# A change to a kernel

A Trainium2 kernel in raw Bass. Each change is traced through the code before it is run; then its result is given, and at the end why.

## The inputs

The reference program's inputs, by name, type and shape:

~~~text
L0_attn_x: float32 [8, 512, 128]
L0_attn_Wq: float32 [128, 128]
L0_attn_bq: float32 [128]
L0_attn_Wk: float32 [128, 128]
L0_attn_bk: float32 [128]
L0_attn_Wv: float32 [128, 128]
L0_attn_bv: float32 [128]
L0_attn_gamma: float32 [128]
L0_attn_beta: float32 [128]
L0_ffn_ln_scale: float32 [128]
L0_ffn_ln_bias: float32 [128]
L0_ffn_attn_w: float32 [128, 128]
L0_ffn_attn_b: float32 [128]
L0_ffn_gate_w: float32 [8, 128]
L0_ffn_w1: float32 [8, 128, 512]
L0_ffn_b1: float32 [8, 512]
L0_ffn_w2: float32 [8, 512, 128]
L0_ffn_b2: float32 [8, 128]
L0_ffn_next_w: float32 [128, 128]
L0_ffn_next_b: float32 [128]
~~~

## The kernel

This version passes the check below. Parts that the changes do not touch are left out, as marked.

~~~python
from contextlib import ExitStack
import concourse.bass as bass
from concourse import mybir
F32 = mybir.dt.float32
BF16 = mybir.dt.bfloat16
I32 = mybir.dt.int32
ALU = mybir.AluOpType
ACT = mybir.ActivationFunctionType
AX = mybir.AxisListType
P = 128
B, T, C = 8, 512, 128
HEADS, DH = 16, 8
E, HID = 8, 512
MB = 2
NT = B * T // P
TB = T // P
STEPS = B // MB
MT = NT // MB
GROUPS = ((0, 2 * TB), (2 * TB, NT - 2 * TB))
EC = T // 2
HC = HID // P
G = 4
NG = HEADS // G
PARTS = 3
VW = DH + 1
SPLIT = PARTS * PARTS * DH
MROW = SPLIT
COPIES = (PARTS, 2 * PARTS - 1)
BIG = 2.0 ** 100
SCALE = float(DH) ** -0.5
RSQRT_SEED = 0x5F3759DF
TOP12 = -4096
class Tokens:
    def __init__(self, eng):
        self.eng, self.counts = eng, {}
    def next(self, sem, n=1):
        key = id(sem)
        count = self.counts.get(key, (sem, 0))[1] + n
        self.counts[key] = (sem, count)
        return count
    def settle(self):
        for sem, count in self.counts.values():
            self.eng.sem_inc(sem, -count)
        self.counts = {}
def rsqrt_newton(link, dve, y, t, a, steps):
    link(dve.tensor_scalar(t.bitcast(I32), a.bitcast(I32), 1, None, ALU.logical_shift_right))
    link(dve.tensor_scalar(y.bitcast(I32), t.bitcast(I32), -1, RSQRT_SEED, ALU.mult, ALU.add))
    for _ in range(steps):
        link(dve.tensor_tensor(t, y, y, ALU.mult))
        link(dve.tensor_tensor(t, t, a, ALU.mult))
        link(dve.tensor_scalar(t, t, -0.5, 1.5, ALU.mult, ALU.add))
        link(dve.tensor_tensor(y, y, t, ALU.mult))
def row_sum(link, dve, total, s16, s8, s4, s2, src):
    add = dve.tensor_tensor
    link(dve.tensor_reduce(s16, src.rearrange("p n (k l) -> p n l k", l=16), AX.X, ALU.add))
    v = s16.rearrange("p n (a b l) -> p n a b l", a=2, b=2)
    link(add(s8, v[:, :, :, 0, :], v[:, :, :, 1, :], ALU.add))
    link(add(s4, s8[:, :, 0, :], s8[:, :, 1, :], ALU.add))
    v = s4.rearrange("p n (a b) -> p n a b", b=2)
    link(add(s2, v[:, :, :, 0], v[:, :, :, 1], ALU.add))
    link(add(total, s2[:, :, 0], s2[:, :, 1], ALU.add))
def build(nc, x, wq, wk, wv, wattn, wnext, w1, w2, cols, rows, out):
    with ExitStack() as ctx:
        build_program(nc, ctx, x, wq, wk, wv, wattn, wnext, w1, w2, cols, rows, out)
def build_program(nc, ctx, x, wq, wk, wv, wattn, wnext, w1, w2, cols, rows, out):
    def sb(name, shape, dt=F32, where=ctx):
        return where.enter_context(nc.sbuf_tensor(name, shape, dt))
    def sem(name):
        return ctx.enter_context(nc.semaphore(name))
    x_tiles = x.rearrange("b (n p) c -> p (b n) c", p=P)
    out_tiles = out.rearrange("b (n p) c -> p (b n) c", p=P)
    q_dram = nc.dram_tensor("q_scratch", (B, PARTS, DH, HEADS, T), BF16, kind="Internal").ap()
    k_dram = nc.dram_tensor("k_scratch", (B, 2 * PARTS - 1, DH, HEADS, T), BF16, kind="Internal").ap()
    mask_dram = nc.dram_tensor("mask_scratch", (NT, P), BF16, kind="Internal").ap()
    x_all = sb("x_all", [P, NT, C])
    xn_all = sb("xn_all", [P, NT, C])
    gate_all = sb("gate_all", [P, NT, C])
    v_all = sb("v_all", [P, NT, HEADS * VW])
    zero_all = sb("zero_all", [P, NT])
    live_all = sb("live_all", [P, NT])
# ... lines 81 to 86 left out
    STACK = MROW + 1 + PARTS
    UNIT_DMAS = 16 * (2 * PARTS + 1)
    w1_room, w2_room = sb("w1_room", [P, E * HID]), sb("w2_room", [P, E * HC * C])
    assert NG * G * T == 2 * E * HID == 2 * E * HC * C
    w1_sb = w1_room[:, :].rearrange("p (e h) -> p e h", e=E)
    w2_sb = w2_room[:, :].rearrange("p (e j d) -> p e j d", e=E, j=HC)
    def stack_of(room):
        return room[:, :].bitcast(BF16).rearrange("p (g h t) -> p g h t", g=NG, h=G)
    qx, kx = [stack_of(w1_room)], [stack_of(w2_room)]
    stack_in = [[sem(f"stack_in{par}_{g}") for g in range(NG)] for par in range(2)]
    ones_in = [sem("ones_in_even"), sem("ones_in_odd")]
    banks = ctx.enter_context(nc.psum_tensor("banks", [P, 8, 512], F32))
    def load_queries(sp, b, par, g):
        src = q_dram[bass.ds(b, 1), :, :, G * g:G * g + G, :].rearrange("b p d h t -> (b p d) (h t)")
        for r in range(PARTS):
            sp.dma_start(qx[par][PARTS * DH * r:PARTS * DH * (r + 1), g].rearrange("p h t -> p (h t)"),
                         src).then_inc(stack_in[par][g], 16)
    def load_keys(sp, b, par, g):
        for r in range(PARTS):
            src = k_dram[bass.ds(b, 1), r:r + PARTS, :, G * g:G * g + G, :].rearrange("b p d h t -> (b p d) (h t)")
            sp.dma_start(kx[par][PARTS * DH * r:PARTS * DH * (r + 1), g].rearrange("p h t -> p (h t)"),
                         src).then_inc(stack_in[par][g], 16)
    def load_mask(sp, b, par, g):
        src = mask_dram[bass.ds(b * TB, TB), :].rearrange("n t -> (n t)")
        sp.dma_start(kx[par][MROW:MROW + 1, g],
                     src.unsqueeze(0).unsqueeze(0).broadcast_to([1, G, T])).then_inc(stack_in[par][g], 16)
    def load_ones(sp, par):
        sp.dma_start(qx[par][MROW:MROW + 1].rearrange("p g h t -> p (g h) t"),
                     ones_b[0:1, :].unsqueeze(1).broadcast_to([1, HEADS, T])).then_inc(ones_in[par], 16)
        sp.dma_start(kx[par][MROW + 1:STACK].rearrange("p g h t -> p (g h) t"),
                     ones_b[:, :].unsqueeze(1).broadcast_to([PARTS, HEADS, T])).then_inc(ones_in[par], 16)
    with ExitStack() as one:
        def s1(name, shape, dt=F32):
            return sb(name, shape, dt, one)
        wq_sb, wk_sb, wv_sb = s1("wq_sb", [P, C]), s1("wk_sb", [P, C]), s1("wv_sb", [P, C])
        wattn_sb, wnext_sb = s1("wattn_sb", [P, C]), s1("wnext_sb", [P, C])
# ... lines 123 to 139 left out
        xn_st = s1("xn_st", [P, STEPS, TB, C])
# ... lines 141 to 154 left out
        TRX, TRL, QB, KB, VB, XB, H0B = range(7)
        x_in = [sem(f"x_in{k}") for k in range(len(GROUPS))]
        rows_in, bias_ready = sem("rows_in"), sem("bias_ready")
        pool_self = sem("pool_self")
# ... lines 159 to 161 left out
        xn_ready, sums_ready = sem("xn_ready"), sem("sums_ready")
        xl_ready, xn_kept = sem("xl_ready"), [sem(f"xn_kept{n}") for n in range(STEPS)]
        keep_ready = sem("keep_ready")
        norm_free = sem("norm_free")
# ... lines 166 to 179 left out
        with nc.Block() as block:
            @block.sync
            def _(sp):
                for k, (t0, n) in enumerate(GROUPS):
                    sp.dma_start(x_all[:, t0:t0 + n, :], x_tiles[:, t0:t0 + n, :]).then_inc(x_in[k], 16)
                    if k == 0:
                        sp.dma_start(rows_sb[:, :, :],
                                     rows.unsqueeze(0).broadcast_to([P, 4, C])).then_inc(rows_in, 16)
                    if k == 1:
                        for dst, src in ((wq_sb, wq), (wk_sb, wk), (wattn_sb, wattn), (wv_sb, wv), (wnext_sb, wnext)):
                            sp.dma_start(dst[:, :], src).then_inc(w_in, 16)
                        sp.dma_start(cols_sb[:, :], cols).then_inc(w_in, 16)
                sp.dma_start(w1_sb, w1.rearrange("e d h -> d e h")).then_inc(w_ffn_in, 16)
                sp.dma_start(w2_sb.rearrange("p e j d -> p (e j) d"),
                             w2.rearrange("e (j p) d -> p (e j) d", p=P)).then_inc(w_ffn_in, 16)
                with sp.Fori(0, MB) as m:
                    tok = Tokens(sp)
                    for n in range(STEPS):
                        sp.wait_ge(keep_ready, tok.next(keep_ready))
                        sp.dma_start(xn_all[:, bass.ds(m * MT + TB * n, TB), :], xn_st[:, n]).then_inc(xn_kept[n], 16)
                        for o in range(2):
                            sp.wait_ge(low_ready, tok.next(low_ready))
                            for k in range(COPIES[o]):
                                dst = (q_dram, k_dram)[o][bass.ds(m * STEPS + n, 1), k].rearrange("b d h t -> (b h) d t")
                                sp.dma_start(dst, parts[:, o, k % PARTS, :]).then_inc(parts_out[o], 16)
                    tok.settle()
                sp.wait_ge(w1_done, MB * STEPS)
                load_queries(sp, 0, 0, 0)
                load_queries(sp, 0, 0, 1)
                sp.wait_ge(w2_done, MB * STEPS)
                load_keys(sp, 0, 0, 0)
                load_ones(sp, 0)
                load_keys(sp, 0, 0, 1)
                sp.wait_ge(mask_out, 16)
                load_mask(sp, 0, 0, 0)
                load_mask(sp, 0, 0, 1)
            @block.gpsimd
            def _(pool):
                pool.memset(ident[:, :], 0.0).then_inc(blank, 1)
                pool.memset(ident_b[:, :], 0.0).then_inc(blank, 1)
                pool.memset(causal[:, :], 0.0).then_inc(blank, 1)
                pool.memset(causalT[:, :], 0.0).then_inc(blank, 1)
                pool.memset(ones_p[:, :], 1.0).then_inc(blank, 1)
                pool.memset(ones_b[:, :], 1.0).then_inc(blank, 1)
                pool.memset(bias_rows[:, :, :], 0.0).then_inc(blank, 1)
                pool.wait_ge(blank, 7)
                for t in (ident, ident_b):
                    pool.affine_select(out=t[:, :], in_=t[:, :], compare_op=ALU.not_equal, fill=1.0, base=0,
                                       pattern=[[-1, P]], channel_multiplier=1).then_inc(blank, 1)
                pool.affine_select(out=causal[:, :], in_=causal[:, :], compare_op=ALU.is_ge, fill=-BIG, base=0,
                                   pattern=[[-1, P]], channel_multiplier=1).then_inc(blank, 1)
                pool.affine_select(out=causalT[:, :], in_=causalT[:, :], compare_op=ALU.is_ge, fill=-BIG, base=0,
                                   pattern=[[1, P]], channel_multiplier=-1).then_inc(blank, 1)
                pool.memset(v_all[:, :, :], 1.0).then_inc(blank, 1)
                pool.wait_ge(blank, 12)
                pool.sem_inc(consts, 2)
                pool.sem_inc(gate_done, 1)
                chain = [0]
                def link(ins):
                    chain[0] += 1
                    ins.then_inc(pool_self, 1)
                    pool.wait_ge(pool_self, chain[0])
                pool.wait_ge(rows_in, 16)
                both = rows_sb[:, 0:2, :]
                link(pool.tensor_copy(bias_part[:, 0], both))
                link(pool.tensor_tensor(bias_rest[:, :, :], both, bias_part[:, 0], ALU.subtract))
                link(pool.tensor_copy(bias_part[:, 1], bias_rest[:, :, :]))
                link(pool.tensor_tensor(bias_part[:, 2], bias_rest[:, :, :], bias_part[:, 1], ALU.subtract))
                for p in range(PARTS):
                    on_p = slice(32 * p, 32 * p + 1)
                    link(pool.tensor_copy(bias_rows[on_p, :, :], bias_part[on_p, p]))
                pool.sem_inc(bias_ready, 1)
                pool.sem_inc(blank, -12)
            @block.vector
            def _(dve):
                chain = [0]
                def link(ins):
                    chain[0] += 1
                    ins.then_inc(dve_self, 1)
                    dve.wait_ge(dve_self, chain[0])
# ... lines 260 to 293 left out
                def quotients(m, n):
# ... lines 295 to 299 left out
                    if m > 0:
                        dve.wait_ge(norm_free, n + 1)
                        dve.wait_ge(xn_kept[n], 16)
                    for in0, by, in1, op, dst in (
                            (qhi, sh, cu, ALU.subtract, wu), (qlo, sh, wu, ALU.add, wu),
# ... lines 305 to 312 left out
                    dve.sem_inc(keep_ready, 1)
                def second_roots(group):
                    at = slice(group[0], group[0] + group[1])
                    link(dve.tensor_scalar(v2[:, at], var[:, at], 1.0 / C, None, ALU.mult))
                    link(tt(v2[:, at], v2[:, at], r[:, at], ALU.mult))
                    link(tt(v2[:, at], v2[:, at], r[:, at], ALU.mult))
                    link(dve.tensor_scalar(v2[:, at], v2[:, at], 1e-5, None, ALU.add))
                    rsqrt_newton(link, dve, y2[:, at], t[:, at], v2[:, at], 3)
                def sums(m, n):
                    tiles = slice(m * MT + TB * n, m * MT + TB * n + TB)
                    row_sum(link, dve, rem[:, tiles], s16[:, tiles, :], s8[:, tiles, :, :], s4[:, tiles, :],
                            s2[:, tiles, :], xn_st[:, n])
                    link(dve.scalar_tensor_tensor(out=norm2[:, n, 1], in0=rem[:, tiles], scalar=-1.0 / C,
                                                  in1=y2[:, tiles], op0=ALU.mult, op1=ALU.mult))
                    link(dve.tensor_copy(norm2[:, n, 0], y2[:, tiles]))
                    dve.sem_inc(sums_ready, 1)
                    link(dve.tensor_scalar(zero_all[:, tiles], rem[:, tiles], 0.0, None, ALU.is_equal))
                def rests(tok):
                    for o in range(2):
                        dve.wait_ge(split_ready, tok.next(split_ready))
                        link(tt(rest[:, o, :], full[:, o, :], parts[:, o, 0, :], ALU.subtract))
                        dve.sem_inc(rest_ready, 1)
                def lows(tok):
                    for o in range(2):
                        dve.wait_ge(mid_ready, tok.next(mid_ready))
                        link(tt(parts[:, o, 2, :], rest[:, o, :], parts[:, o, 1, :], ALU.subtract))
                        dve.sem_inc(low_ready, 1)
                def gate(tok, i):
                    dve.wait_ge(tah_ready, tok.next(tah_ready))
                    link(dve.scalar_tensor_tensor(out=gate_all[:, TB * i:TB * i + TB, :].rearrange("p n c -> p (n c)"),
                                                  in0=tah[:, :], scalar=1.0, in1=gel[:, :],
                                                  op0=ALU.add, op1=ALU.mult))
                    dve.sem_inc(gate_done, 1)
                tok = Tokens(dve)
                dve.wait_ge(x_in[0], 16)
                variances(GROUPS[0])
                roots(GROUPS[0])
                quotients(0, 0)
                second_roots(GROUPS[0])
                sums(0, 0)
                quotients(0, 1)
                sums(0, 1)
                dve.wait_ge(x_in[1], 16)
                rests(tok)
                variances(GROUPS[1])
                lows(tok)
                roots(GROUPS[1])
                for i in range(2, MB * STEPS):
                    quotients(i // STEPS, i % STEPS)
                    rests(tok)
                    if i == 2:
                        second_roots(GROUPS[1])
                    sums(i // STEPS, i % STEPS)
                    gate(tok, i - 2)
                    lows(tok)
                dve.sem_inc(xn_ready, 1)
                dve.sem_inc(sums_ready, 1)
                link(dve.tensor_scalar(live_all[:, :], zero_all[:, :], -1.0, 1.0, ALU.mult, ALU.add))
                dve.tensor_scalar(mask_b[:, :], zero_all[:, :], -BIG, None, ALU.mult).then_inc(mask_ready, 1)
                rests(tok)
                gate(tok, MB * STEPS - 2)
                lows(tok)
                gate(tok, MB * STEPS - 1)
                tok.settle()
            @block.scalar
            def _(act):
                act.wait_ge(w_in, 16 * 6)
                act.wait_ge(consts, 1)
                act.sem_inc(vb_free, 1)
                act.sem_inc(parts_out[0], 16 * COPIES[0])
                act.sem_inc(parts_out[1], 16 * COPIES[1])
                def second_norm(tok, n):
                    act.wait_ge(sums_ready, tok.next(sums_ready))
                    for k in range(TB):
                        ins = act.activation(xl_st[:, n, k, :], xn_st[:, n, k, :], ACT.Identity,
                                             bias=norm2[:, n, 1, k:k + 1], scale=norm2[:, n, 0, k:k + 1])
                    ins.then_inc(xl_ready, 1)
                def norm_out(tok, n):
                    act.wait_ge(trx_done, tok.next(trx_done))
                    act.activation(xnT[:, n % 2, :], banks[:, TRX, :], ACT.Copy).then_inc(xnT_ready, 1)
                def second_out(tok):
                    act.wait_ge(trl_done, tok.next(trl_done))
                    act.activation(xlT[:, :], banks[:, TRL, :], ACT.Identity, bias=ln_bias,
                                   scale=ln_scale).then_inc(xlT_ready, 1)
                def product_out(tok):
                    act.wait_ge(xa_done, tok.next(xa_done))
                    act.activation(xaT[:, :], banks[:, XB, :], ACT.Identity, bias=attn_b).then_inc(xaT_ready, 1)
                def gelu_out(tok):
                    act.wait_ge(next_done, tok.next(next_done))
                    act.wait_ge(gate_done, tok.next(gate_done))
                    act.activation(gel[:, :], banks[:, VB, :], ACT.Gelu).then_inc(act_self, 1)
                    act.wait_ge(act_self, tok.next(act_self))
                    act.sem_inc(vb_free, 1)
                    product_out(tok)
                    act.activation(tah[:, :], gel[:, :], ACT.Tanh, scale=0.5).then_inc(tah_ready, 1)
                tok = Tokens(act)
                norm_out(tok, 0)
                second_norm(tok, 0)
                second_out(tok)
                product_out(tok)
                tok.settle()
                with act.Fori(0, MB) as m:
                    tok = Tokens(act)
                    for n in range(STEPS):
                        for o, bias, done in ((0, bq, q_done), (1, bk, k_done)):
                            act.wait_ge(done, tok.next(done))
                            act.wait_ge(parts_out[o], tok.next(parts_out[o], 16 * COPIES[o]))
                            act.activation(full[:, o, :], banks[:, QB + o, :], ACT.Relu, bias=bias)
                            act.activation(parts[:, o, 0, :], banks[:, QB + o, :], ACT.Relu,
                                           bias=bias).then_inc(split_ready, 1)
                        act.wait_ge(v_done, tok.next(v_done))
                        at = bass.ds(m * (STEPS * TB) + n * TB, TB)
                        act.activation(v_all[:, at, :].rearrange("p n (h w) -> p n h w", w=VW)[:, :, :, 0:DH],
                                       banks[:, VB, :].rearrange("p (n h d) -> p n h d", n=TB, d=DH),
                                       ACT.Relu).then_inc(vb_free, 1)
                        for h in range(2):
                            bank = H0B if h == 0 else QB
                            for j in range(HC):
                                if j % 2 == 0:
                                    act.wait_ge(h_done, tok.next(h_done))
                                ins = act.activation(hid[:, h, j, :],
                                                     banks[:, bank + j // 2, EC * (j % 2):EC * (j % 2) + EC],
                                                     ACT.Gelu, bias=b1[2 * n + h][j])
                            ins.then_inc(hid_ready, 1)
                            act.wait_ge(rest_ready, tok.next(rest_ready))
                            act.activation(parts[:, h, 1, :], rest[:, h, :], ACT.Copy).then_inc(mid_ready, 1)
                        second_norm(tok, (n + 1) % STEPS)
# ... lines 440 to 454 left out
            def _(pe):
                mm = pe.matmul
                pe.wait_ge(w_in, 16 * 6)
                pe.wait_ge(consts, 2)
                def transposes(tok, n, ready, rows_u, bank, done):
                    pe.wait_ge(ready, tok.next(ready))
                    for k in range(TB):
                        ins = pe.transpose(banks[:, bank, P * k:P * k + P], rows_u[:, n, k, :], ident[:, :])
                    ins.then_inc(done, 1)
                def normed(tok, n):
                    transposes(tok, n, xn_ready, xn_st, TRX, trx_done)
                def second_normed(tok, n):
                    transposes(tok, n, xl_ready, xl_st, TRL, trl_done)
                def attn_product(tok, n):
                    pe.wait_ge(xlT_ready, tok.next(xlT_ready))
                    mm(banks[:, XB, :], wattn_sb[:, :], xlT[:, :], start=True, stop=False)
                    pe.wait_ge(xnT_ready, tok.next(xnT_ready))
                    mm(banks[:, XB, :], ident[:, :], xnT[:, n % 2, :], start=False, stop=True).then_inc(xa_done, 1)
                tok = Tokens(pe)
                normed(tok, 0)
                second_normed(tok, 0)
                attn_product(tok, 0)
                tok.settle()
                with pe.Fori(0, MB) as m:
                    tok = Tokens(pe)
                    def bias_first(row):
                        return mm(banks[:, VB, :], ones_p[:, :],
                                  bias_rows[:, row:row + 1, :].broadcast_to([P, TB, C]), start=True, stop=False)
                    def next_product():
                        pe.wait_ge(eoT_ready, tok.next(eoT_ready))
                        bias_first(1).then_inc(w2_done, 1)
                        for k in range(TB):
                            ins = mm(banks[:, VB, P * k:P * k + P], eoT[:, P * k:P * k + P], wnext_sb[:, :],
                                     start=False, stop=(k == TB - 1))
                        ins.then_inc(next_done, 1)
                    for n in range(STEPS):
                        xT = xnT[:, n % 2, :]
                        mm(banks[:, QB, :], wq_sb[:, :], xT, start=True, stop=True).then_inc(q_done, 1)
                        mm(banks[:, KB, :], wk_sb[:, :], xT, start=True, stop=True).then_inc(k_done, 1)
                        pe.wait_ge(vb_free, tok.next(vb_free))
                        if n == 0:
                            pe.wait_ge(bias_ready, 1)
                        bias_first(0)
                        for k in range(TB):
                            ins = mm(banks[:, VB, P * k:P * k + P], xT[:, P * k:P * k + P], wv_sb[:, :],
                                     start=False, stop=(k == TB - 1))
                        ins.then_inc(v_done, 1)
                        pe.wait_ge(xaT_ready, tok.next(xaT_ready))
                        if n == 0:
                            pe.wait_ge(w_ffn_in, 32)
                        for h in range(2):
                            bank = H0B if h == 0 else QB
                            if h == 1:
                                pe.wait_ge(vb_free, tok.next(vb_free))
                            for j in range(HC):
                                ins = mm(banks[:, bank + j // 2, EC * (j % 2):EC * (j % 2) + EC],
                                         w1_sb[:, 2 * n + h, P * j:P * j + P], xaT[:, EC * h:EC * h + EC],
                                         start=True, stop=True)
                                if h == 0 and j == 0:
                                    ins.then_inc(norm_free, 1)
                                if j % 2 == 1:
                                    ins.then_inc(h_done, 1)
                        for h in range(2):
                            pe.wait_ge(hid_ready, tok.next(hid_ready))
                            for j in range(HC):
                                ins = mm(banks[:, XB, EC * h:EC * h + EC], w2_sb[:, 2 * n + h, j, :],
                                         hid[:, h, j, :], start=(j == 0), stop=(j == HC - 1))
                                if h == 0 and j == 0:
                                    ins.then_inc(w1_done, 1)
                        ins.then_inc(eo_done, 1)
                        second_normed(tok, (n + 1) % STEPS)
                        normed(tok, (n + 1) % STEPS)
                        next_product()
                        attn_product(tok, n + 1)
                    tok.settle()
                pe.wait_ge(mask_ready, 1)
                pe.transpose(banks[:, TRX, :].bitcast(BF16)[0:NT, 0:P], mask_b[:, :],
                             ident_b[:, :]).then_inc(maskT_done, 1)
    with ExitStack() as two:
        def s2b(name, shape, dt=F32):
            return sb(name, shape, dt, two)
        SCHUNKS = ([(3, (h,)) for h in range(G)] + [(2, (h,)) for h in range(G)]
                   + [(1, (0, 1)), (1, (2, 3)), (0, (0, 1)), (0, (2, 3))])
        KCHUNKS = [(TB - 1 - q, heads) for q, heads in SCHUNKS]
        NCH, RING = len(SCHUNKS), 3
        assert NCH % RING == 0
        PT0 = [sum(G * (T - P * i) for i in range(k)) for k in range(TB + 1)]
        vg = s2b("vg", [P, NG, TB, G * VW])
        pt = s2b("pt", [P, PT0[TB]])
        mx = s2b("mx", [P, 2, G, TB])
        mneg = s2b("mneg", [P, 2, G * TB])
        mparts = s2b("mparts", [P, 2, P], BF16)
        mT = s2b("mT", [PARTS * G * TB, 2, P], BF16)
        ots = s2b("ots", [P, T])
        rec = s2b("rec", [P, TB, G])
        att = s2b("att", [P, TB, C])
        res = s2b("res", [P, TB, C])
        seed = s2b("seed", [P, 2, TB])
        newton = s2b("newton", [P, TB])
        mix = s2b("mix", [P, 2, TB, C])
        mixed = s2b("mixed", [P, TB, C])
        half = s2b("half", [P, 2, C])
        stats = s2b("stats2", [P, TB, 6])
        aggr = s2b("aggr2", [P, TB, 2])
        bits = s2b("bits", [P, TB])
        for name, stacks in (("q_odd", qx), ("k_odd", kx)):
            stacks.append(stack_of(s2b(name, [P, E * HID])))
        S0, ST0, OT, MISC = 0, RING, 2 * RING, 2 * RING + 1
        mrow_in = [sem("mrow_in0"), sem("mrow_in1")]
        s_done, s_free = sem("s_done"), sem("s_free")
        mparts_ready, mt_done, mT_ready, misc_free = (sem(n) for n in (
            "mparts_ready", "mt_done", "mT_ready", "misc_free"))
        st_done, exp_done, p_free = sem("st_done"), sem("exp_done"), sem("p_free")
        ot_done, ots_ready, otr_done = sem("ot_done"), sem("ots_ready"), sem("otr_done")
        dve_self, act_self, pool_self = sem("dve_self2"), sem("act_self2"), sem("pool_self2")
        mx_ready, stats_ready, res_free, out_ready, out_stored, out_free = (sem(n) for n in (
            "mx_ready", "stats_ready", "res_free", "out_ready", "out_stored", "out_free"))
        factors_ready, half_out = sem("factors_ready"), sem("half_out")
        with nc.Block() as block:
            @block.sync
            def _(sp):
                def maxima(tok, par, g):
                    sp.wait_ge(mT_ready, tok.next(mT_ready))
                    sp.dma_start(qx[par][MROW + 1:STACK, g].rearrange("p h (n t) -> p (h n) t", t=P),
                                 mT[:, g % 2, :]).then_inc(mrow_in[g % 2], 16)
                def load(b, par, g):
                    load_queries(sp, b, par, g)
                    load_keys(sp, b, par, g)
                    load_mask(sp, b, par, g)
                def batch(tok, b):
                    par, first, last = b % 2, b == 0, b == B - 1
                    for g in range(NG):
                        if g < NG - 1:
                            maxima(tok, par, g + 1)
                        elif not last:
                            maxima(tok, 1 - par, 0)
                        if not last:
                            load(b + 1, 1 - par, g)
                        if g == 3 and not first:
                            store(tok, b - 1)
                    if last:
                        for k in range(0, TB, 2):
                            sp.wait_ge(half_out, k // 2 + 1)
                            sp.dma_start(out_tiles[:, b * TB + k:b * TB + k + 2, :],
                                         mixed[:, k:k + 2, :]).then_inc(out_stored, 16)
                        sp.wait_ge(out_stored, tok.next(out_stored, 32))
                def store(tok, b):
                    sp.wait_ge(out_ready, tok.next(out_ready))
                    sp.dma_start(out_tiles[:, bass.ds(b * TB, TB), :], mixed[:, :, :]).then_inc(out_stored, 16)
                    sp.wait_ge(out_stored, tok.next(out_stored, 16))
                    sp.sem_inc(out_free, 1)
                for o in range(2):
                    sp.wait_ge(parts_out[o], 16 * COPIES[o])
                for g in range(2, NG):
                    load(0, 0, g)
                load_ones(sp, 1)
                tok = Tokens(sp)
                maxima(tok, 0, 0)
                for b in range(B):
                    batch(tok, b)
            @block.gpsimd
            def _(pool):
                pool.sem_inc(out_free, 1)
                tt = pool.tensor_tensor
                chain = [0]
                def link(ins):
                    chain[0] += 1
                    ins.then_inc(pool_self, 1)
                    pool.wait_ge(pool_self, chain[0])
                def maxima(tok, u):
                    pool.wait_ge(mx_ready, tok.next(mx_ready))
                    part = [mparts[:, u % 2, G * TB * p:G * TB * (p + 1)] for p in range(PARTS)]
                    link(pool.tensor_scalar(mneg[:, 0], mx[:, u % 2].rearrange("p h n -> p (h n)"), -1.0, None, ALU.mult))
                    link(pool.tensor_copy(part[0], mneg[:, 0]))
                    link(tt(mneg[:, 1], mneg[:, 0], part[0], ALU.subtract))
                    link(pool.tensor_copy(part[1], mneg[:, 1]))
                    tt(part[2], mneg[:, 1], part[1], ALU.subtract).then_inc(mparts_ready, 1)
                def values_in(b, g):
                    pool.tensor_copy(vg[:, g], v_all[:, bass.ds(b * TB, TB), G * VW * g:G * VW * (g + 1)])
                def normalise(tok):
                    var, y = seed[:, 0], seed[:, 1]
                    pool.wait_ge(stats_ready, tok.next(stats_ready))
                    for _ in range(3):
                        link(tt(newton[:, :], y, y, ALU.mult))
                        link(tt(newton[:, :], newton[:, :], var, ALU.mult))
                        link(pool.tensor_scalar(newton[:, :], newton[:, :], -0.5, 1.5, ALU.mult, ALU.add))
                        link(tt(y, y, newton[:, :], ALU.mult))
                    link(tt(mix[:, 0], res[:, :, :], aggr[:, :, 0:1].broadcast_to([P, TB, C]), ALU.subtract))
                    link(tt(mix[:, 1], mix[:, 0], y.unsqueeze(2).broadcast_to([P, TB, C]), ALU.mult))
                    pool.sem_inc(res_free, 1)
                def mix_out(tok, b):
                    at = bass.ds(b * TB, TB)
                    link(tt(mix[:, 0], mix[:, 1], half[:, 0:1, :].broadcast_to([P, TB, C]), ALU.mult))
                    link(tt(mix[:, 1], mix[:, 0], half[:, 1:2, :].broadcast_to([P, TB, C]), ALU.add))
                    link(tt(mix[:, 0], mix[:, 1], gate_all[:, at, :], ALU.mult))
                    pool.wait_ge(out_free, tok.next(out_free))
                    tt(mixed[:, :, :], mix[:, 0], x_all[:, at, :], ALU.add).then_inc(out_ready, 1)
                def last_factors(tok, b):
                    at = bass.ds(b * TB, TB)
                    link(tt(mix[:, 1], gate_all[:, at, :], half[:, 1:2, :].broadcast_to([P, TB, C]), ALU.mult))
                    link(tt(mix[:, 1], mix[:, 1], x_all[:, at, :], ALU.add))
                    pool.wait_ge(out_free, tok.next(out_free))
                    link(tt(mix[:, 0], gate_all[:, at, :], half[:, 0:1, :].broadcast_to([P, TB, C]), ALU.mult))
                    pool.sem_inc(factors_ready, 1)
                def batch(tok, b):
                    first, last = b == 0, b == B - 1
                    for g in range(NG):
                        if not (last and g >= NG - 2):
                            maxima(tok, g + 2)
                        if g == 0 and not first:
                            values_in(b, NG - 1)
                        if g > 0 and not last:
                            values_in(b + 1, g - 1)
                        if g == 1 and not first:
                            normalise(tok)
                        if g == 2 and not first:
                            mix_out(tok, b - 1)
                    if last:
                        last_factors(tok, b)
                for g in range(NG):
                    values_in(0, g)
                link(pool.memset(mparts[:, :, :], 0.0))
                tok = Tokens(pool)
                for u in range(2):
                    maxima(tok, u)
                for b in range(B):
                    batch(tok, b)
            @block.vector
            def _(dve):
                chain = [0]
                def link(ins):
                    chain[0] += 1
                    ins.then_inc(dve_self, 1)
                    dve.wait_ge(dve_self, chain[0])
                tt = dve.tensor_tensor
                def chunk(tok, u, c):
                    q, heads = SCHUNKS[c]
                    w = P * (q + 1)
                    dve.wait_ge(s_done, tok.next(s_done))
                    ins = dve.tensor_reduce(mx[:, u % 2, heads[0]:heads[-1] + 1, q],
                                            banks[:, S0 + c % RING, 0:w * len(heads)].rearrange(
                                                "p (h k) -> p h k", k=w), AX.X, ALU.max)
                    if c + 1 < len(SCHUNKS):
                        ins.then_inc(s_free, 1)
                    else:
                        link(ins)
                        dve.sem_inc(s_free, 1)
                        dve.sem_inc(mx_ready, 1)
                def attended(tok, b, g):
                    dve.wait_ge(otr_done, tok.next(otr_done))
                    v = banks[:, MISC, :].rearrange("p (n j w) -> p n j w", n=TB, j=G)
                    link(dve.reciprocal(rec[:, :, :], v[:, :, :, DH]))
                    live = live_all[:, bass.ds(b * TB, TB)].unsqueeze(2).broadcast_to([P, TB, G])
                    link(tt(rec[:, :, :], rec[:, :, :], live, ALU.mult))
                    link(tt(att[:, :, G * DH * g:G * DH * (g + 1)].rearrange("p n (j d) -> p n j d", d=DH),
                            v[:, :, :, 0:DH], rec[:, :, :].unsqueeze(3).broadcast_to([P, TB, G, DH]), ALU.mult))
                    dve.sem_inc(misc_free, 1)
                def last_rows():
                    link(dve.tensor_scalar(seed[:, 0], aggr[:, :, 1], 1e-8, None, ALU.add))
                    rsqrt_newton(link, dve, seed[:, 1], bits[:, :], seed[:, 0], 3)
                    dve.wait_ge(factors_ready, 1)
                    for k in range(0, TB, 2):
                        two = slice(k, k + 2)
                        for i in (k, k + 1):
                            ins = dve.tensor_scalar(res[:, i, :], res[:, i, :], aggr[:, i, 0:1], seed[:, 1, i:i + 1],
                                                    ALU.subtract, ALU.mult)
                        link(ins)
                        link(tt(res[:, two, :], res[:, two, :], mix[:, 0, two, :], ALU.mult))
                        tt(mixed[:, two, :], res[:, two, :], mix[:, 1, two, :], ALU.add).then_inc(half_out, 1)
                def batch_stats(tok, b, piece):
                    if piece == 0:
                        dve.wait_ge(res_free, tok.next(res_free))
                        link(tt(res[:, :, :], att[:, :, :], xn_all[:, bass.ds(b * TB, TB), :], ALU.add))
                    if piece == 1:
                        for k in range(TB):
                            ins = dve.bn_stats(stats[:, k, :], res[:, k, :])
                        link(ins)
                    if piece == 2:
                        for k in range(TB):
                            ins = dve.bn_aggr(aggr[:, k, :], stats[:, k, :])
                        link(ins)
                    if piece == 3:
                        link(dve.tensor_scalar(seed[:, 0], aggr[:, :, 1], 1e-8, None, ALU.add))
                        rsqrt_newton(link, dve, seed[:, 1], bits[:, :], seed[:, 0], 0)
                        dve.sem_inc(stats_ready, 1)
                def batch(tok, b):
                    first, last = b == 0, b == B - 1
                    for g in range(NG):
                        for c in range(NCH):
                            if not (last and g >= NG - 2):
                                chunk(tok, g + 2, c)
                            if c == 7 and g > 0:
                                attended(tok, b, g - 1)
                            if not first:
                                if (g, c) == (0, 7):
                                    attended(tok, b - 1, NG - 1)
                                for piece, at in enumerate(((0, 8), (0, 11), (1, 2), (1, 4))):
                                    if (g, c) == at:
                                        batch_stats(tok, b - 1, piece)
                    if last:
                        attended(tok, b, NG - 1)
                        for piece in range(3):
                            batch_stats(tok, b, piece)
                        last_rows()
                link(dve.tensor_scalar(half[:, :, :], rows_sb[:, 2:4, :], 0.5, None, ALU.mult))
                link(dve.memset(banks[:, OT, :], 0.0))
                dve.sem_inc(s_free, RING)
                dve.sem_inc(res_free, 1)
                dve.sem_inc(misc_free, 1)
                tok = Tokens(dve)
                for u in range(2):
                    for c in range(NCH):
                        chunk(tok, u, c)
                for b in range(B):
                    batch(tok, b)
            @block.scalar
            def _(act):
                def maxima(tok, u):
                    act.wait_ge(mt_done, tok.next(mt_done))
                    act.activation(mT[:, u % 2, :], banks[:, MISC, :].bitcast(BF16)[0:PARTS * G * TB, 0:P],
                                   ACT.Copy).then_inc(act_self, 1)
                    act.wait_ge(act_self, tok.next(act_self))
                    act.sem_inc(mT_ready, 1)
                    act.sem_inc(misc_free, 1)
                def output(tok):
                    act.wait_ge(ot_done, tok.next(ot_done))
                    act.activation(ots[:, :], banks[:, OT, :], ACT.Copy).then_inc(ots_ready, 1)
                def weights(k, h0, nh):
                    n = T - P * k
                    return pt[:, PT0[k] + h0 * n:PT0[k] + (h0 + nh) * n]
                def batch(tok, b):
                    first, last = b == 0, b == B - 1
                    for g in range(NG):
                        for j, (k, heads) in enumerate(KCHUNKS):
                            act.wait_ge(st_done, tok.next(st_done))
                            if heads[0] == 0 and k < TB - 1:
                                act.wait_ge(p_free, tok.next(p_free))
                            act.activation(weights(k, heads[0], len(heads)),
                                           banks[:, ST0 + j % RING, 0:(T - P * k) * len(heads)],
                                           ACT.Exp, scale=SCALE).then_inc(exp_done, 1)
                            if j == 3 and not (first and g == 0):
                                output(tok)
                            if j == 3 and not (last and g == NG - 1):
                                maxima(tok, g + 1)
                    if last:
                        output(tok)
                act.sem_inc(exp_done, RING)
                act.sem_inc(p_free, 3)
                tok = Tokens(act)
                maxima(tok, 0)
                for b in range(B):
                    batch(tok, b)
            @block.tensor
            def _(pe):
                mm = pe.matmul
                def chunk(tok, par, u, c):
                    q, heads = SCHUNKS[c]
                    g, w = u % NG, P * (q + 1)
                    by = par if u < NG else 1 - par
                    pe.wait_ge(s_free, tok.next(s_free))
                    for i, h in enumerate(heads):
                        o = banks[:, S0 + c % RING, w * i:w * i + w]
                        mm(o, qx[by][0:MROW + 1, g, h, P * q:P * q + P], kx[by][0:MROW + 1, g, h, 0:w],
                           start=True, stop=False)
                        ins = mm(o[:, w - P:w], ident_b[:, :], causal[:, :], start=False, stop=True)
                    ins.then_inc(s_done, 1)
                def maxima(tok, u):
                    pe.wait_ge(mparts_ready, tok.next(mparts_ready))
                    pe.wait_ge(misc_free, tok.next(misc_free))
                    pe.transpose(banks[:, MISC, :].bitcast(BF16)[:, 0:P], mparts[:, u % 2],
                                 ident_b[:, :]).then_inc(mt_done, 1)
                def keys(tok, par, g, j):
                    k, heads = KCHUNKS[j]
                    n = T - P * k
                    pe.wait_ge(exp_done, tok.next(exp_done))
                    for i, h in enumerate(heads):
                        o = banks[:, ST0 + j % RING, n * i:n * i + n]
                        mm(o, kx[par][0:STACK, g, h, P * k:P * k + P], qx[par][0:STACK, g, h, P * k:T],
                           start=True, stop=False)
                        ins = mm(o[:, 0:P], ident_b[:, :], causalT[:, :], start=False, stop=True)
                    ins.then_inc(st_done, 1)
                def values(g, k):
                    n = T - P * k
                    for h in range(G):
                        ins = mm(banks[32 * h:32 * h + VW, OT, P * k:T], vg[:, g, k, VW * h:VW * h + VW],
                                 pt[:, PT0[k] + h * n:PT0[k] + h * n + n], start=(k == 0), stop=(k == TB - 1),
                                 skip_group_check=True)
                    ins.then_inc(ot_done if k == TB - 1 else p_free, 1)
                def outputs(tok):
                    pe.wait_ge(ots_ready, tok.next(ots_ready))
                    pe.wait_ge(misc_free, tok.next(misc_free))
                    for k in range(TB):
                        ins = pe.transpose(banks[:, MISC, P * k:P * k + P], ots[:, P * k:P * k + P], ident[:, :])
                    ins.then_inc(otr_done, 1)
                def batch(tok, b):
                    par, first, last = b % 2, b == 0, b == B - 1
                    for g in range(NG):
                        ahead = not (last and g >= NG - 2)
                        behind = not (first and g == 0)
                        prev = (g - 1) % NG
                        pe.wait_ge(mrow_in[g % 2], tok.next(mrow_in[g % 2], 16))
                        for j in range(NCH):
                            keys(tok, par, g, j)
                            if behind and j == 2:
                                values(prev, 2)
                                values(prev, 3)
                            if j == 10:
                                values(g, 0)
                                values(g, 1)
                            for c in ((), (0,), (1,), (2, 3))[j] if j < 4 else (j,):
                                if not ahead:
                                    break
                                if first and (g, c) == (2, 0):
                                    pe.wait_ge(ones_in[1], 32)
                                if c == 0:
                                    loaded = stack_in[par if g + 2 < NG else 1 - par][(g + 2) % NG]
                                    pe.wait_ge(loaded, tok.next(loaded, UNIT_DMAS))
                                chunk(tok, par, g + 2, c)
                            if j == 3 and not (last and g == NG - 1):
                                maxima(tok, g + 1)
                            if j == 7 and behind:
                                outputs(tok)
                    if last:
                        pe.wait_ge(exp_done, tok.next(exp_done, RING))
                        values(NG - 1, TB - 2)
                        values(NG - 1, TB - 1)
                        outputs(tok)
                pe.wait_ge(ones_in[0], 32)
                tok = Tokens(pe)
                for u in range(2):
                    pe.wait_ge(stack_in[0][u], tok.next(stack_in[0][u], UNIT_DMAS))
                    for c in range(NCH):
                        chunk(tok, 0, u, c)
                        if (u, c) == (1, 5):
                            maxima(tok, 0)
                for b in range(B):
                    batch(tok, b)
_COLS = ["L0_attn_bq", "L0_attn_bk", "L0_ffn_ln_scale", "L0_ffn_ln_bias", "L0_ffn_attn_b"]
_ROWS = ["L0_attn_bv", "L0_ffn_next_b", "L0_attn_gamma", "L0_attn_beta"]
def kernel(**inputs):
    import numpy as np
    import concourse.bacc as bacc
    from concourse.bass_utils import run_bass_kernel_spmd
    a = {k: np.asarray(v) for k, v in inputs.items()}
    b1 = a["L0_ffn_b1"].reshape(E * HC, P)
    arrays = {
        "x": a["L0_attn_x"],
        "wq": a["L0_attn_Wq"], "wk": a["L0_attn_Wk"], "wv": a["L0_attn_Wv"],
        "wattn": a["L0_ffn_attn_w"].T, "wnext": a["L0_ffn_next_w"].T,
        "w1": a["L0_ffn_w1"], "w2": a["L0_ffn_w2"],
        "cols": np.concatenate([np.stack([a[k] for k in _COLS]), a["L0_ffn_b2"], b1]).T,
        "rows": np.stack([a[k] for k in _ROWS]),
    }
    nc = bacc.Bacc("TRN2", target_bir_lowering=False, num_devices=1)
    maps, args = {}, []
    for name, v in arrays.items():
        v = np.ascontiguousarray(v)
        maps[f"in_{name}_dram"] = v
        args.append(nc.dram_tensor(f"in_{name}_dram", v.shape, mybir.dt.from_np(v.dtype), kind="ExternalInput").ap())
    args.append(nc.dram_tensor("out_0_dram", (B, T, C), F32, kind="ExternalOutput").ap())
    build(nc, *args)
    r = run_bass_kernel_spmd(nc, [maps], core_ids=[0])
    return r.results[0]["out_0_dram"]
~~~

## The check

Each version is built for the chip and then run in the instruction-level simulator with its race detector on. The run must end, and the outputs must be finite and agree with the reference within bounds. A version can fail by a data race, a semaphore race, a deadlock, NaN or inf, wrong values, a read of memory that it has not written, or a refusal by the build. The simulator fills memory that was never written with NaN and refuses most reads of bytes that still belong to an earlier tile. The race detector takes semaphore waits and drains, with what follows from them, as order. Queue order serves between TensorE's matmuls and transposes, except in the row-tile case below; on another engine it does not order a compute instruction's write after an earlier compute instruction's read, whatever the distance. It also counts as data races, when nothing orders them, two engines on one PSUM bank and 32-partition quadrant, reads included; two matmuls from different row tiles of one tiling mode into one bank and quadrant; and two Pool instructions in which different Q7 cores both read or both write the same 16 partitions, the cores being counted from each operand's start partition. A wait on an engine's compute instruction covers its earlier compute instructions. Most reads of SBUF or PSUM bytes last written under another tensor's name are refused, padding included.

## Change 1, to the kernel above

~~~diff
--- before.py
+++ after.py
@@ -373,6 +373,8 @@
                 gate(tok, MB * STEPS - 2)
                 lows(tok)
                 gate(tok, MB * STEPS - 1)
+                for kept in xn_kept:
+                    dve.wait_ge(kept, 16 * MB)
                 tok.settle()
             @block.scalar
             def _(act):
@@ -540,7 +542,7 @@
         assert NCH % RING == 0
         PT0 = [sum(G * (T - P * i) for i in range(k)) for k in range(TB + 1)]
         vg = s2b("vg", [P, NG, TB, G * VW])
-        pt = s2b("pt", [P, PT0[TB]])
+        pt = s2b("pt", [P, 2, PT0[TB]])
         mx = s2b("mx", [P, 2, G, TB])
         mneg = s2b("mneg", [P, 2, G * TB])
         mparts = s2b("mparts", [P, 2, P], BF16)
@@ -564,7 +566,7 @@
         s_done, s_free = sem("s_done"), sem("s_free")
         mparts_ready, mt_done, mT_ready, misc_free = (sem(n) for n in (
             "mparts_ready", "mt_done", "mT_ready", "misc_free"))
-        st_done, exp_done, p_free = sem("st_done"), sem("exp_done"), sem("p_free")
+        st_done, exp_done = sem("st_done"), sem("exp_done")
         ot_done, ots_ready, otr_done = sem("ot_done"), sem("ots_ready"), sem("otr_done")
         dve_self, act_self, pool_self = sem("dve_self2"), sem("act_self2"), sem("pool_self2")
         mx_ready, stats_ready, res_free, out_ready, out_stored, out_free = (sem(n) for n in (
@@ -779,27 +781,24 @@
                 def output(tok):
                     act.wait_ge(ot_done, tok.next(ot_done))
                     act.activation(ots[:, :], banks[:, OT, :], ACT.Copy).then_inc(ots_ready, 1)
-                def weights(k, h0, nh):
+                def weights(u, k, h0, nh):
                     n = T - P * k
-                    return pt[:, PT0[k] + h0 * n:PT0[k] + (h0 + nh) * n]
+                    return pt[:, u % 2, PT0[k] + h0 * n:PT0[k] + (h0 + nh) * n]
                 def batch(tok, b):
                     first, last = b == 0, b == B - 1
                     for g in range(NG):
                         for j, (k, heads) in enumerate(KCHUNKS):
                             act.wait_ge(st_done, tok.next(st_done))
-                            if heads[0] == 0 and k < TB - 1:
-                                act.wait_ge(p_free, tok.next(p_free))
-                            act.activation(weights(k, heads[0], len(heads)),
+                            act.activation(weights(g, k, heads[0], len(heads)),
                                            banks[:, ST0 + j % RING, 0:(T - P * k) * len(heads)],
                                            ACT.Exp, scale=SCALE).then_inc(exp_done, 1)
+                            if j == 3 and not (last and g == NG - 1):
+                                maxima(tok, g + 1)
                             if j == 3 and not (first and g == 0):
                                 output(tok)
-                            if j == 3 and not (last and g == NG - 1):
-                                maxima(tok, g + 1)
                     if last:
                         output(tok)
                 act.sem_inc(exp_done, RING)
-                act.sem_inc(p_free, 3)
                 tok = Tokens(act)
                 maxima(tok, 0)
                 for b in range(B):
@@ -833,13 +832,15 @@
                            start=True, stop=False)
                         ins = mm(o[:, 0:P], ident_b[:, :], causalT[:, :], start=False, stop=True)
                     ins.then_inc(st_done, 1)
-                def values(g, k):
-                    n = T - P * k
-                    for h in range(G):
-                        ins = mm(banks[32 * h:32 * h + VW, OT, P * k:T], vg[:, g, k, VW * h:VW * h + VW],
-                                 pt[:, PT0[k] + h * n:PT0[k] + h * n + n], start=(k == 0), stop=(k == TB - 1),
-                                 skip_group_check=True)
-                    ins.then_inc(ot_done if k == TB - 1 else p_free, 1)
+                def values(g):
+                    for k in range(TB):
+                        n = T - P * k
+                        for h in range(G):
+                            at = PT0[k] + h * n
+                            ins = mm(banks[32 * h:32 * h + VW, OT, P * k:T], vg[:, g, k, VW * h:VW * h + VW],
+                                     pt[:, g % 2, at:at + n], start=(k == 0), stop=(k == TB - 1),
+                                     skip_group_check=True)
+                    ins.then_inc(ot_done, 1)
                 def outputs(tok):
                     pe.wait_ge(ots_ready, tok.next(ots_ready))
                     pe.wait_ge(misc_free, tok.next(misc_free))
@@ -855,12 +856,6 @@
                         pe.wait_ge(mrow_in[g % 2], tok.next(mrow_in[g % 2], 16))
                         for j in range(NCH):
                             keys(tok, par, g, j)
-                            if behind and j == 2:
-                                values(prev, 2)
-                                values(prev, 3)
-                            if j == 10:
-                                values(g, 0)
-                                values(g, 1)
                             for c in ((), (0,), (1,), (2, 3))[j] if j < 4 else (j,):
                                 if not ahead:
                                     break
@@ -872,12 +867,13 @@
                                 chunk(tok, par, g + 2, c)
                             if j == 3 and not (last and g == NG - 1):
                                 maxima(tok, g + 1)
+                            if j == 3 and behind:
+                                values(prev)
                             if j == 7 and behind:
                                 outputs(tok)
                     if last:
                         pe.wait_ge(exp_done, tok.next(exp_done, RING))
-                        values(NG - 1, TB - 2)
-                        values(NG - 1, TB - 1)
+                        values(NG - 1)
                         outputs(tok)
                 pe.wait_ge(ones_in[0], 32)
                 tok = Tokens(pe)
~~~

### Trace

1. Hunks in order.
 (a) Block one, VectorE tail: waits `xn_kept[n] >= 16 * MB` for four n.
 (b) `pt` becomes `[P, 2, PT0[TB]]`, which moves every later tensor of the second scope.
 (c) `p_free` is no longer created.
 (d) ScalarE: `weights` picks half `u % 2`, the `p_free` wait and seed go, and `maxima(tok, g + 1)` precedes `output(tok)` at j == 3.
 (e) PE: `values(g)` does all four k and increments `ot_done` once.
 (f) PE: the calls at j == 2 and j == 10 go. `values(prev)` comes at j == 3 after `maxima`, and the tail calls `values(NG - 1)` once. Bank OT is involved.

2. Hunk (a). Each `xn_kept[n]` gets 16 per trip of m, so 32 in all, and `16 * MB` = 32. Can the two DMAs on one semaphore mix? `quotients(1, n)` waits `xn_kept[n] >= 16` before `keep_ready` lets SP issue the second, so they never overlap. Can the wait hang? SP issues the last copy after `keep_ready`, and its earlier waits need only `keep_ready` and `low_ready`. VectorE has finished all `lows` by then. The wait ends.

3. Hunk (b), space. PT0[TB] = 4 * (512 + 384 + 256 + 128) = 5120 floats, 20 KiB, now 40 KiB. Known outer tensors: 16 + 16 + 16 + 18 + 16 + 16 = 98 KiB plus small constants. The second scope: vg 2304, pt 40960, then 14848 of small tensors up to `bits`, then two stacks of 16384, giving about 90900 bytes or 88.8 KiB. The sum is near 187 KiB plus a few KiB for the hidden outer lines. The Trainium skill's SBUF page gives about 208 KiB usable per partition, so more than 10 KiB remains.

4. Hunk (b), what lies underneath. The second scope reuses first-scope bytes. Which first-scope bytes can a DMA still be reading? `xn_st` through the xn copies, and `parts` through the q and k copies. The first is now closed by step 2's wait before block two's VectorE work. For `parts`, SP waits `parts_out` at the start of block two. `pt` is first written after `mrow_in`, whose DMA SP issues after that wait, so `pt` over `parts` is ordered. `q_odd` and `k_odd` are filled by SP after it too. The tensors written earlier are vg, mx, mneg, mparts and half. Their new offsets in the scope are 0, 43264 to 44032, and 56960. The place of `parts` is in left-out lines, so an overlap there can be neither shown nor ruled out.

5. Hunk (d), write after read on `pt`. Unit u writes half u % 2; NG = 4 is even, so `g % 2` keeps alternating across batches. Who frees the half read by `values` of unit u-2? That call sits in unit u-1 at j == 3. The first exp of unit u waits `st_done` from `keys(u, 0)`, a later PE instruction. The skill's TensorE page states that matmuls complete in program order, so `act.wait_ge(st_done, ...)` covers the reads. Removing `p_free` loses nothing here.

6. Read after write on `pt`. `exp_done` is seeded with 3. At unit u, j = 3, `keys` waits 12u + 4, which means 12u + 1 exps. All twelve of unit u-1 are in. First use: u = 1 waits 16, so 13 exps. Unit 31 waits 376, so 373 exps, and 372 are needed. Tail: 384 + 3 = 387, so all 384 exps. The final half is 3 % 2 = 1, matching unit 31's writes.

7. Hunks (e) and (f), bank OT. `values(prev)` starts with k = 0 and `start=True` over all 512 columns, each head in its own quadrant; k = 1 to 3 accumulate within it. Could ScalarE still be reading OT for the preceding unit? PE passed `ots_ready` in `outputs` at j == 7 of unit u-1 before the next `values` at j == 3 of unit u. At first use VectorE's memset precedes `s_free`, on which `chunk` waited. Rows 9 to 31 of each quadrant keep zeros: the flags clear bits, not data, and nothing accumulates into them. The operand slices remain K = 128, one row tile.

8. `vg` overwrite. Pool's `values_in(b + 1, g - 1)` in unit g follows `maxima(tok, g + 2)`, which waits `mx_ready`. That follows VectorE's chunk 11, fed by `s_done` of the PE chunk at j = 11 of unit g. `values(g - 1)` ran on PE at j = 3 of the same unit, so the read is done. Slot 3 is refilled in unit 0 of the next batch after `maxima(tok, 2)`, behind `values(3)` at j = 3 there. In the other direction, refills precede a later pool `maxima` whose `mparts_ready` PE takes before the reading unit; the last, `values_in(7, 3)`, precedes the `maxima` whose increment PE takes in unit (7, 2).

9. Is there a cycle at j == 3? PE issues keys 3, chunks 2 and 3, `maxima`, then `values(prev)`. ScalarE does exp 3, `maxima` on `mt_done`, then `output` on `ot_done`: the same order. From unit (0, 2) on, PE maxima needs `misc_free` from `attended` of the preceding unit at c == 7, which needs only `otr_done` of that unit. Then keys 4 to 7 need exps up to j = 4, which ScalarE reaches after `output`. PE's `outputs` at j == 7 waits `ots_ready`, already producible, and `misc_free` from ScalarE's maxima. No cycle appears.

10. `misc_free` has increments from ScalarE and VectorE. Could a wait be met by the wrong one? The use of MISC alternates: PE maxima, ScalarE increment, PE outputs, VectorE increment. Each increment depends on the previous PE user, so only one is ever outstanding. In unit (0, 0) there is no output, and the maxima takes the ScalarE increment of `maxima(0)`. At unit (7, 3) no maxima runs: `outputs` at j == 7 takes the VectorE increment, and the tail takes the next one.

11. Counts of `ot_done`: 31 calls in the loop plus one at the tail, against 31 `output` calls plus one. `ots` is rewritten only after `ot_done` of a `values` issued behind the transposes that read it. `mT[:, u % 2]` is rewritten after `mt_done`, behind PE's wait on `mrow_in` for unit u-2, whose DMA read that half. The names `prev` and `behind` still exist, and no printed use of `p_free` remains.

12. Weighing. No certain fault emerged. The riskiest new access is ScalarE's unguarded write into `pt[:, u % 2]`, closed by `act.wait_ge(st_done, tok.next(st_done))` behind the PE reads. The residual doubt is the shifted small tensors over `parts`, whose address is not printed. The expectation is a pass.

Verdict before the run: it passes the check (chance of passing: 77 in 100).

### Result

The version passed the check. It also gave the right result on a Trainium2 chip.

## Why change 1 passed

A near version failed with a data race:

~~~text
RaceCondition: Single-core race (core 0)
WRITE(half) without proper synchronization with prior op READ(xn_st) that updates xn_kept3 to 32, but this WRITE only waited on xn_kept3 >= 16. The prior op is SDMA packets on HWDGE queue of SP (qSPDynamicHW) engines 0,1,2,3,4,5,6,7,8,9,10,11,12,13,14,15 (#73 on engine 0).
Prior Instruction I-239 :  SP DMACopy out=[dt.float32@xn_all_set:R[SP_tmp_237][[4096, 128], [1, 512]]] in=[dt.float32@xn_st_set+1536:[[2048, 128], [1, 512]]] queue=qSPDynamicHW mode=Copy oob_is_err=True cce_op=AluOpType.bypass single_packet=False ant_dge_precooked=False  update:S[xn_kept3]+=16
[cut]
~~~

From that version to this one:

~~~diff
--- before.py
+++ after.py
@@ -374,4 +374,6 @@
                 lows(tok)
                 gate(tok, MB * STEPS - 1)
+                for kept in xn_kept:
+                    dve.wait_ge(kept, 16 * MB)
                 tok.settle()
             @block.scalar
~~~

The easiest place to break is memory that changes owner between the two scopes. Doubling `pt` to `[P, 2, PT0[TB]]` adds 20 KiB ahead of `mx`, `mneg`, `half` and the rest, so those tensors land on other first-scope bytes. `xn_st` is read by SP's copies into `xn_all`, and in the second trip of `m` VectorE waits only `dve.wait_ge(xn_kept[n], 16)`, which covers the first trip's copy. The near version has no later wait. Its message names exactly that: a write of `half` against the read of `xn_st` that takes `xn_kept3` to 32, with a wait of only 16.

The added lines `for kept in xn_kept:` and `dve.wait_ge(kept, 16 * MB)` wait for both copies of each slot before VectorE leaves block one, so its write of `half` in block two comes after every copy. The deciding rule, that a count short of a DMA's full completion count does not show its read over, is in the Trainium skill's DMA page; the message applies it.

Dropping `p_free` holds because unit u-2's `values` is issued before the `keys` whose `st_done` ScalarE awaits before rewriting that half, and matmuls complete in program order (TensorE page).

The trace in hindsight. Steps 2 and 4 decided the reuse risk and step 5 the `pt` halves; the near run confirms the former. Step 4's offsets hold: `mx`, `mneg` and `mparts` fill 43264 to 44032, and `half` begins at 56960. Its list of the tensors written earlier is false in leaving out `mT`, at 44032 to 44544, which ScalarE's `maxima(tok, 0)` writes before the first `mrow_in` DMA. Step 3's "14848 of small tensors" already includes `half`, `stats`, `aggr` and `bits`, and its approximate total for the scope holds; room remains. Steps 3 and 4 rested on left-out lines. The simulator pass closes the doubt over `parts` in the simulator; the chip run gave the right result.

To carry over. When a tensor in a later scope grows, check each tensor placed after it against DMAs that still read the earlier scope's bytes, and look for a wait on their last completion count, not the count of an earlier trip.
